# Causal attention: semaphore set for the rounded value tiles reduced; local renaming and line wrapping in head attention

A Trainium2 kernel in raw Bass, reviewed for correctness before it was run.

## The reference

~~~python
import numpy as np
import jax
import jax.numpy as jnp
def _softmax(x, axis=-1):
    return jax.nn.softmax(x, axis=axis)
def _gelu(x):
    return jax.nn.gelu(x, approximate=True)
def _silu(x):
    return jax.nn.silu(x)
def _sigmoid(x):
    return jax.nn.sigmoid(x)
def _layernorm(x, axis=-1, eps=1e-05):
    m = jnp.mean(x, axis=axis, keepdims=True)
    v = jnp.var(x, axis=axis, keepdims=True)
    return (x - m) / jnp.sqrt(v + eps)
def _scatter_add(tgt, idx, src, axis=0):
    return tgt.at[idx].add(src)
def _segment_sum(src, seg, n):
    return jax.ops.segment_sum(src, seg, n)
kernel_name = 'mk_prb_d1_jaxref_r4_27c7b6'
def setup_inputs(seed: int=0):
    np.random.seed(seed)
    _w = jnp.asarray
    def _L0_attn_setup():
        import jax, jax.numpy as jnp
        import numpy as np
        B, S, D = (4, 512, 256)
        key = jax.random.key(seed)
        k1, k2 = jax.random.split(key)
        x = jax.random.normal(k1, (B, S, D), dtype=jnp.float32)
        W = jax.random.normal(k2, (2 * D, D), dtype=jnp.float32) * 0.02
        return {'x': x, 'W': W}
    _L0_attn_in = _L0_attn_setup()
    def _L0_ffn_setup():
        import jax, jax.numpy as jnp
        import numpy as np
        D = 256
        H = 16
        DH = D // H
        DC = D // 4
        HID = 512
        G = 2
        EPG = 4
        E = G * EPG
        TOPK = 2
        EPS = 1e-06
        B, T = (2, 512)
        def _rope_sincos(t, dh):
            inv_freq = 1.0 / 10000.0 ** (jnp.arange(0, dh, 2, dtype=jnp.float32) / dh)
            ang = jnp.arange(t, dtype=jnp.float32)[:, None] * inv_freq[None, :]
            return (jnp.sin(ang), jnp.cos(ang))
        def _apply_rope(x, sin, cos):
            x1 = x[..., ::2]
            x2 = x[..., 1::2]
            r = jnp.stack([x1 * cos - x2 * sin, x1 * sin + x2 * cos], axis=-1)
            return r.reshape(x.shape)
        def _swiglu(x):
            a, b = jnp.split(x, 2, axis=-1)
            return jax.nn.silu(a) * b
        def _rmsnorm(x, w):
            return x * jax.lax.rsqrt(jnp.mean(x * x, axis=-1, keepdims=True) + EPS) * w
        key = jax.random.key(seed)
        ks = jax.random.split(key, 14)
        s = 0.02
        return {'src': jax.random.normal(ks[0], (B, T, D), jnp.float32), 'Wq': jax.random.normal(ks[1], (D, D), jnp.float32) * s, 'Wk_c': jax.random.normal(ks[2], (D, DC), jnp.float32) * s, 'Wv_c': jax.random.normal(ks[3], (D, DC), jnp.float32) * s, 'Wk': jax.random.normal(ks[4], (DC, D), jnp.float32) * s, 'Wv': jax.random.normal(ks[5], (DC, D), jnp.float32) * s, 'Wo': jax.random.normal(ks[6], (D, D), jnp.float32) * s, 'W_shared_in': jax.random.normal(ks[7], (D, 2 * HID), jnp.float32) * s, 'W_shared_out': jax.random.normal(ks[8], (HID, D), jnp.float32) * s, 'W1_shared': jax.random.normal(ks[9], (D, 2 * HID), jnp.float32) * s, 'W2_experts': jax.random.normal(ks[10], (E, HID, D), jnp.float32) * s, 'Wg_gate': jax.random.normal(ks[11], (D, G), jnp.float32) * s, 'We_gate': jax.random.normal(ks[12], (D, E), jnp.float32) * s, 'group_bias': jnp.zeros((G,), jnp.float32), 'expert_bias': jnp.zeros((E,), jnp.float32), 'norm1_w': jnp.ones((D,), jnp.float32), 'norm2_w': jnp.ones((D,), jnp.float32)}
    _L0_ffn_in = _L0_ffn_setup()
    _d = {'L0_attn_x': _L0_attn_in['x'], 'L0_attn_W': _L0_attn_in['W'], 'L0_ffn_Wq': _L0_ffn_in['Wq'], 'L0_ffn_Wk_c': _L0_ffn_in['Wk_c'], 'L0_ffn_Wv_c': _L0_ffn_in['Wv_c'], 'L0_ffn_Wk': _L0_ffn_in['Wk'], 'L0_ffn_Wv': _L0_ffn_in['Wv'], 'L0_ffn_Wo': _L0_ffn_in['Wo'], 'L0_ffn_W_shared_in': _L0_ffn_in['W_shared_in'], 'L0_ffn_W_shared_out': _L0_ffn_in['W_shared_out'], 'L0_ffn_W1_shared': _L0_ffn_in['W1_shared'], 'L0_ffn_W2_experts': _L0_ffn_in['W2_experts'], 'L0_ffn_Wg_gate': _L0_ffn_in['Wg_gate'], 'L0_ffn_We_gate': _L0_ffn_in['We_gate'], 'L0_ffn_group_bias': _L0_ffn_in['group_bias'], 'L0_ffn_expert_bias': _L0_ffn_in['expert_bias'], 'L0_ffn_norm1_w': _L0_ffn_in['norm1_w'], 'L0_ffn_norm2_w': _L0_ffn_in['norm2_w']}
    _x0 = _d['L0_attn_x']
    _d['L0_attn_x'] = jax.random.normal(jax.random.fold_in(jax.random.key(seed), 1), (4, 1024, 256), dtype=_x0.dtype)
    del _x0
    return _d
def reference(L0_attn_x, L0_attn_W, L0_ffn_Wq, L0_ffn_Wk_c, L0_ffn_Wv_c, L0_ffn_Wk, L0_ffn_Wv, L0_ffn_Wo, L0_ffn_W_shared_in, L0_ffn_W_shared_out, L0_ffn_W1_shared, L0_ffn_W2_experts, L0_ffn_Wg_gate, L0_ffn_We_gate, L0_ffn_group_bias, L0_ffn_expert_bias, L0_ffn_norm1_w, L0_ffn_norm2_w):
    def _L0_attn_ref(x, W):
        import jax, jax.numpy as jnp
        import numpy as np
        B, S, D = (4, 512, 256)
        d = x.shape[-1]
        kv = x @ W.T
        K, V = (kv[..., :d], kv[..., d:])
        n = x.shape[-2]
        causal = jnp.tril(jnp.ones((n, n), dtype=bool))
        mask = jnp.where(causal, jnp.float32(0.0), -jnp.inf).astype(x.dtype)
        scores = jnp.einsum('bqd,bkd->bqk', x, K) + mask
        attn = jax.nn.softmax(scores, axis=-1)
        return x + jnp.einsum('bqk,bkd->bqd', attn, V)
    def _L0_ffn_ref(src, Wq, Wk_c, Wv_c, Wk, Wv, Wo, W_shared_in, W_shared_out, W1_shared, W2_experts, Wg_gate, We_gate, group_bias, expert_bias, norm1_w, norm2_w):
        import jax, jax.numpy as jnp
        import numpy as np
        D = 256
        H = 16
        DH = D // H
        DC = D // 4
        HID = 512
        G = 2
        EPG = 4
        E = G * EPG
        TOPK = 2
        EPS = 1e-06
        B, T = (2, 512)
        def _rope_sincos(t, dh):
            inv_freq = 1.0 / 10000.0 ** (jnp.arange(0, dh, 2, dtype=jnp.float32) / dh)
            ang = jnp.arange(t, dtype=jnp.float32)[:, None] * inv_freq[None, :]
            return (jnp.sin(ang), jnp.cos(ang))
        def _apply_rope(x, sin, cos):
            x1 = x[..., ::2]
            x2 = x[..., 1::2]
            r = jnp.stack([x1 * cos - x2 * sin, x1 * sin + x2 * cos], axis=-1)
            return r.reshape(x.shape)
        def _swiglu(x):
            a, b = jnp.split(x, 2, axis=-1)
            return jax.nn.silu(a) * b
        def _rmsnorm(x, w):
            return x * jax.lax.rsqrt(jnp.mean(x * x, axis=-1, keepdims=True) + EPS) * w
        Bb, Tt, C = src.shape
        q = (src @ Wq).reshape(Bb, Tt, H, DH).transpose(0, 2, 1, 3)
        k = (src @ Wk_c @ Wk).reshape(Bb, Tt, H, DH).transpose(0, 2, 1, 3)
        v = (src @ Wv_c @ Wv).reshape(Bb, Tt, H, DH).transpose(0, 2, 1, 3)
        sin, cos = _rope_sincos(Tt, DH)
        q = _apply_rope(q, sin, cos)
        k = _apply_rope(k, sin, cos)
        attn = jnp.einsum('bhqd,bhkd->bhqk', q, k) / np.sqrt(DH).astype(np.float32)
        attn = jax.nn.softmax(attn, axis=-1)
        sa = jnp.einsum('bhqk,bhkd->bhqd', attn, v)
        sa = sa.transpose(0, 2, 1, 3).reshape(Bb, Tt, C) @ Wo
        x = _rmsnorm(src + sa, norm1_w)
        S = Bb * Tt
        flat = x.reshape(S, C)
        shared = _swiglu(flat @ W_shared_in) @ W_shared_out
        g_probs = jax.nn.softmax(flat @ Wg_gate + group_bias, -1)
        g_idx = jnp.argmax(g_probs, axis=-1)
        e_logits = flat @ We_gate + expert_bias
        e_group = jnp.arange(E) // EPG
        in_group = e_group[None, :] == g_idx[:, None]
        e_probs = jax.nn.softmax(jnp.where(in_group, e_logits, -jnp.inf), -1)
        g_prob = jnp.take_along_axis(g_probs, g_idx[:, None], axis=1)
        p_expert = e_probs * g_prob
        topv, topi = jax.lax.top_k(p_expert, TOPK)
        w = jnp.zeros((S, E), flat.dtype).at[jnp.arange(S)[:, None], topi].set(topv)
        h = _swiglu(flat @ W1_shared)
        routed = jnp.zeros_like(shared)
        for e in range(E):
            routed = routed + h @ W2_experts[e] * w[:, e:e + 1]
        out = x + (shared + routed).reshape(Bb, Tt, C)
        return _rmsnorm(out, norm2_w)
    x = L0_attn_x
    xn = _layernorm(x, axis=-1)
    x = x + _L0_attn_ref(xn, L0_attn_W) + _L0_ffn_ref(xn, L0_ffn_Wq, L0_ffn_Wk_c, L0_ffn_Wv_c, L0_ffn_Wk, L0_ffn_Wv, L0_ffn_Wo, L0_ffn_W_shared_in, L0_ffn_W_shared_out, L0_ffn_W1_shared, L0_ffn_W2_experts, L0_ffn_Wg_gate, L0_ffn_We_gate, L0_ffn_group_bias, L0_ffn_expert_bias, L0_ffn_norm1_w, L0_ffn_norm2_w)
    return x
_drawn_inputs = setup_inputs
def setup_inputs(seed=0):
    import zlib
    import numpy as np
    out = dict(_drawn_inputs(seed))
    spreads = {'L0_ffn_group_bias': (0.0, 0.8),
     'L0_ffn_expert_bias': (0.0, 0.8),
     'L0_ffn_norm1_w': (1.0, 0.2),
     'L0_ffn_norm2_w': (1.0, 0.2)}
    factors = {'L0_ffn_Wq': 8.0,
     'L0_ffn_Wk_c': 8.0,
     'L0_ffn_Wv_c': 8.0,
     'L0_ffn_Wk': 8.0,
     'L0_ffn_Wv': 8.0,
     'L0_ffn_Wo': 8.0,
     'L0_ffn_W_shared_in': 6.492,
     'L0_ffn_W_shared_out': 6.516,
     'L0_ffn_W1_shared': 8.0,
     'L0_ffn_W2_experts': 8.0,
     'L0_ffn_Wg_gate': 8.0,
     'L0_ffn_We_gate': 8.0}
    for name, (base, spread) in spreads.items():
        noise = np.random.default_rng([zlib.crc32(name.encode()), seed]).standard_normal(out[name].shape)
        drawn = base * np.exp(spread * noise) if base else spread * noise
        out[name] = jnp.asarray(drawn.astype(out[name].dtype))
    for name, factor in factors.items():
        out[name] = (out[name] * factor).astype(out[name].dtype)
    return out
~~~

## The kernel before

This version passed the check below.

Parts that the change does not touch are left out, as marked.

~~~python
import concourse.bass as bass
from concourse import mybir
from contextlib import ExitStack, contextmanager
F32 = mybir.dt.float32
BF16 = mybir.dt.bfloat16
F32R = mybir.dt.float32r
ACT = mybir.ActivationFunctionType
ALU = mybir.AluOpType
AX = mybir.AxisListType
P = 128
B, S, D = 4, 1024, 256
N = B * S
CH = 512
NCH = N // CH
TPC = CH // P
KD = D // P
H, DH = 16, 16
GH = 4
NG = H // GH
VW = 2 * DH
HID, E = 512, 8
EPG = 4
KH = HID // P
GATES = 2 + E
DC = D // 4
QT = S // P
LN_EPS, RMS_EPS = 1e-5, 1e-6
MASKED = -3.0e38
HI, LO = 0, 1
PASSES = ((HI, HI), (HI, LO), (LO, HI))
QTERM = (0, 0, 1, 0, 2, 1)
KTERM = (0, 1, 0, 2, 0, 1)
NT = len(QTERM)
DOTS = NT * DH
SHIFT = 3
@contextmanager
def stage_semaphores(nc):
    taken = []
    def take(name):
        taken.append(nc.alloc_semaphore(name))
# ... lines 41 to 50 left out
class HeadInputs:
    RING = 3
    AHEAD = RING - 1
    LOADS = 2 * NT
    def __init__(self, nc, ctx, q_d, k_d, vh_d):
        self.dram = (q_d, k_d, vh_d)
        self.q6, self.k6, self.vh = [], [], []
        self.values = ctx.enter_context(nc.sbuf_tensor("h_values", [P, QT, GH, DH], F32))
        for i in range(self.AHEAD):
            self.add_set(nc, ctx)
    def add_set(self, nc, ctx):
        i = len(self.vh)
        sb = lambda name, shape, dt: ctx.enter_context(nc.sbuf_tensor(f"{name}{i}", shape, dt))
# ... lines 64 to 89 left out
class Turning:
    LINKS = 9
    STORES = 6
    def __init__(self, nc, ctx, heads, q_d, k_d):
        sb = lambda name, shape, dt=F32: ctx.enter_context(nc.sbuf_tensor(name, shape, dt))
# ... lines 95 to 123 left out
def project(nc, x, w_kv_t, w_q, w_kc, w_vc, w_k, w_v, rope_cos, rope_sin,
            xn_d, xnT_d, kaT_d, va_d, vh_d, causal, turning):
    with ExitStack() as ctx:
        sb = lambda name, shape, dt=F32: ctx.enter_context(nc.sbuf_tensor(name, shape, dt))
# ... lines 128 to 151 left out
        ps = [ctx.enter_context(nc.psum_tensor(f"p_ps{i}", [P, 2, CH], F32)) for i in range(4)]
        T, KA, VA, Q, KVC, K, V = range(7)
        BANKS = {T: 0, KVC: 1, KA: 2, VA: 3, Q: 0, K: 1, V: 2}
# ... lines 155 to 173 left out
        LINKS = 3
        TURNS = NCH // 2
# ... lines 176 to 188 left out
        CAUSAL_FROM = NCH - 2
        passed = sem("p_passed")
        with nc.Block() as block:
            @block.gpsimd
            def _(pool):
# ... lines 194 to 198 left out
                def sine(it, s):
                    pool.wait_ge(sw_done[s], it + 1)
                    for j in range(2 * KD):
                        last = nc.gpsimd.tensor_tensor(swap[:, j, :], swap[:, j, :], sin[:, s, :], ALU.mult)
                    last.then_inc(sin_done[s], 1)
                def slot(it, s, c):
# ... lines 205 to 262 left out
            def _(act):
# ... lines 264 to 273 left out
                def take(it, s, j):
# ... lines 275 to 285 left out
                    if stored:
                        act.wait_ge(st[stored][s], it * 16)
                    nc.scalar.activation(dst, src, ACT.Copy).then_inc(taken[j][s], 1)
                def high(it, s):
                    act.wait_ge(rot_done[s], it + 1)
                    act.wait_ge(st["parts"][s], it * 96)
                    nc.scalar.activation(parts[s][:, 0, :, :], rot[:, :, :], ACT.Copy).then_inc(hi_done[s], 1)
                def middle(it, s):
                    act.wait_ge(rest_done[s], it + 1)
                    nc.scalar.activation(parts[s][:, 1, :, :], rest[:, :, :], ACT.Copy).then_inc(mid_done[s], 1)
                def slot(it, s, c):
                    if exists(c, 0):
# ... lines 298 to 320 left out
            def _(dve):
# ... lines 322 to 337 left out
                def norm(it, s):
                    n = it * 2 + s
                    dve.wait_ge(sd_done[s], it + 1)
                    link(nc.vector.reciprocal(rstd[:, :], sd[s][:, :]), n * LINKS + 3)
                    dve.wait_ge(st["xn"][s], it * 16)
                    dve.wait_ge(made[T][s], it)
                    for j in range(TPC):
                        ins = nc.vector.tensor_scalar(xn[s][:, j, :], xin[s][:, j, :], mv[:, j, 0:1],
                                                      rstd[:, j:j + 1], ALU.subtract, ALU.mult)
                    ins.then_inc(xn_done[s], 1)
                def turn(it, s, before):
# ... lines 349 to 353 left out
                    nc.vector.tensor_tensor(rot[:, :, :], qk[:, :, :],
                                            cos[:, s:s + 1, :].broadcast_to([P, 2 * KD, CH]), ALU.mult)
                    partners(it, s)
                def partners(it, s):
# ... lines 358 to 448 left out
class CausalInputs:
    LOADS = 4
# ... lines 451 to 454 left out
    def add_set(self, nc, ctx):
        s = len(self.sets)
        sb = lambda name, shape: ctx.enter_context(nc.sbuf_tensor(f"{name}{s}", shape, F32))
# ... lines 458 to 464 left out
def causal_attention(nc, inputs, ya_d, heads, turning):
    with ExitStack() as ctx:
        sb = lambda name, shape, dt=F32: ctx.enter_context(nc.sbuf_tensor(name, shape, dt))
# ... lines 468 to 478 left out
        pT = [[sb(f"a_pT{s}_{part}", [P, QT, P], F32R) for part in (HI, LO)] for s in range(2)]
        vp = [[sb(f"a_v{s}_{part}", [P, QT, D], F32R) for part in (HI, LO)] for s in range(2)]
        ya = two("a_ya", [P, D])
        sc = [ctx.enter_context(nc.psum_tensor(f"a_sc{i}", [P, S], F32)) for i in range(2)]
        tp = [ctx.enter_context(nc.psum_tensor(f"a_tp{i}", [P, 4, P], F32)) for i in range(2)]
        out = [ctx.enter_context(nc.psum_tensor(f"a_out{i}", [P, CH], F32)) for i in range(2)]
        const_set = sem("a_const_set")
        loaded = sems("a_loaded")
        heads_in = sem("a_heads_in")
        turning_links = sem("a_turning_links")
        parts_stored = sem("a_parts_stored")
        values_in = sem("a_values_in")
        values_spread = sem("a_values_spread")
        sum_ones_set = sem("a_sum_ones_set")
        passed = sem("a_passed")
        scored = sems("a_scored")
        masked = sems("a_masked")
        max_done = sems("a_max_done")
        exp_done = sems("a_exp_done")
        turned = sems("a_turned")
        turned_rounded = sems("a_turned_rounded")
        turned_out = sems("a_turned_out")
        v_rounded = sems("a_v_rounded")
        v_split = sems("a_v_split")
        v_used = sems("a_v_used")
        mixed = sems("a_mixed")
        inv_done = sems("a_inv_done")
        ya_done = sems("a_ya_done")
        ya_stored = sems("a_ya_stored")
        U = 2 * QT
        ORDER = [t for i in range(QT // 2) for t in (QT - 1 - i, i)]
        where = lambda u: (u // QT, ORDER[u % QT])
        GROUPS = [[(g, min(4, i + 1 - g)) for g in range(0, i + 1, 4)] for i in range(QT)]
        FIRST = [sum(len(GROUPS[where(v)[1]]) for v in range(u)) for u in range(U)]
        PER = FIRST[-1] + len(GROUPS[where(U - 1)[1]])
        assert PER % 2 == 0
        with nc.Block() as block:
            @block.gpsimd
            def _(pool):
                nc.gpsimd.memset(ident[:, :], 0.0).then_inc(const_set, 1)
                nc.gpsimd.memset(mask[:, :], 0.0).then_inc(const_set, 1)
                pool.wait_ge(const_set, 2)
                nc.gpsimd.affine_select(out=ident[:, :], in_=ident[:, :], compare_op=ALU.not_equal, fill=1.0,
                                        base=0, pattern=[[-1, P]], channel_multiplier=1).then_inc(const_set, 1)
                nc.gpsimd.affine_select(out=mask[:, :], in_=mask[:, :], compare_op=ALU.is_ge, fill=MASKED,
                                        base=0, pattern=[[-1, P]], channel_multiplier=1).then_inc(const_set, 1)
                turning.finish(pool, turning_links)
                for s in range(2):
                    turning.store(pool, (NCH - 2 + s) * CH, s, parts_stored)
                for n in range(HeadInputs.AHEAD):
                    heads.load(pool, n, n, heads_in)
                for n in range(HeadInputs.AHEAD):
                    nc.gpsimd.memset(heads.vh[n][:, :, :, :].rearrange("p j h w -> p (j h w)"), 1.0)\
                        .then_inc(sum_ones_set, 1)
                    pool.wait_ge(values_spread, n)
                    heads.load_values(pool, n // NG * S, n % NG * GH, values_in)
                    pool.wait_ge(values_in, (n + 1) * 16)
                    pool.wait_ge(sum_ones_set, n + 1)
# ... lines 537 to 558 left out
            def _(pe):
                pe.wait_ge(const_set, 4)
                with pe.Fori(0, B // 2) as it:
# ... lines 562 to 575 left out
                    for u in range(U):
                        s, i = where(u)
                        pe.wait_ge(exp_done[u % 2], it * (U // 2) + u // 2 + 1)
                        for g, (first, count) in enumerate(GROUPS[i]):
                            f = FIRST[u] + g
                            pe.wait_ge(turned_out[f % 2], it * (PER // 2) + f // 2)
                            for j in range(first, first + count):
                                ins = nc.tensor.transpose(tp[f % 2][:, j - first, :],
                                                          probs[u % 2][:, j * P:(j + 1) * P], ident[:, :])
                            ins.then_inc(turned[f % 2], 1)
                        if u + 2 < U:
                            score(u + 2)
                        pe.wait_ge(ya_done[u % 2], it * (U // 2) + u // 2)
                        if u % QT == 0:
                            pe.wait_ge(v_split[s], it + 1)
                        for g, (first, count) in enumerate(GROUPS[i]):
                            f = FIRST[u] + g
                            pe.wait_ge(turned_out[f % 2], it * (PER // 2) + f // 2 + 1)
                            for j in range(first, first + count):
                                for n, (left, right) in enumerate(PASSES):
                                    ins = nc.tensor.matmul(out[u % 2][:, 0:D], pT[u % 2][left][:, j, :],
                                                           vp[s][right][:, j, :], start=j == 0 and n == 0,
                                                           stop=j == i and n == len(PASSES) - 1)
                        ins.then_inc(mixed[u % 2], 1)
                        if u % QT == QT - 1:
                            pe.wait_ge(mixed[u % 2], it * (U // 2) + u // 2 + 1)
                            pe.sem_inc(v_used[s], 1)
            @block.scalar
            def _(act):
                with act.Fori(0, B // 2) as it:
                    for u in range(U):
                        s, i = where(u)
                        if u % QT == 0:
                            act.wait_ge(loaded[s], (it + s) * CausalInputs.LOADS * 16)
                            act.wait_ge(v_used[s], it)
                            nc.scalar.activation(vp[s][HI][:, :, :], va[s][:, :, :], ACT.Copy).then_inc(v_rounded[s], 1)
                        act.wait_ge(max_done[u % 2], it * (U // 2) + u // 2 + 1)
                        act.wait_ge(mixed[u % 2], it * (U // 2) + u // 2)
                        act.wait_ge(inv_done[u % 2], it * (U // 2) + u // 2)
                        nc.scalar.activation(probs[u % 2][:, 0:(i + 1) * P], sc[u % 2][:, 0:(i + 1) * P], ACT.Exp,
                                             bias=negm[u % 2][:, :], accum_out=rowsum[u % 2][:, :])\
                            .then_inc(exp_done[u % 2], 1)
                        for g, (first, count) in enumerate(GROUPS[i]):
                            f = FIRST[u] + g
                            act.wait_ge(turned[f % 2], it * (PER // 2) + f // 2 + 1)
                            nc.scalar.activation(pT[u % 2][HI][:, first:first + count, :], tp[f % 2][:, 0:count, :],
                                                 ACT.Copy).then_inc(turned_rounded[f % 2], 1)
            @block.vector
            def _(dve):
                dve.wait_ge(const_set, 4)
                with dve.Fori(0, B // 2) as it:
                    def maximum(u):
                        s, i = where(u)
                        dve.wait_ge(scored[u % 2], it * (U // 2) + u // 2 + 1)
                        diag = sc[u % 2][:, i * P:(i + 1) * P]
                        nc.vector.tensor_tensor(diag, diag, mask[:, :], ALU.add).then_inc(masked[u % 2], 1)
                        dve.wait_ge(masked[u % 2], it * (U // 2) + u // 2 + 1)
                        nc.vector.tensor_reduce(negm[u % 2][:, :], sc[u % 2][:, 0:(i + 1) * P], AX.X, ALU.max,
                                                negate=True).then_inc(max_done[u % 2], 1)
                    def finish(u):
                        s, i = where(u)
                        dve.wait_ge(mixed[u % 2], it * (U // 2) + u // 2 + 1)
                        dve.wait_ge(inv_done[u % 2], it * (U // 2) + u // 2 + 1)
                        dve.wait_ge(ya_stored[u % 2], (it * (U // 2) + u // 2) * 16)
                        nc.vector.scalar_tensor_tensor(ya[u % 2][:, :], out[u % 2][:, 0:D], inv[u % 2][:, :],
                                                       x[s][:, i, :], ALU.mult, ALU.add).then_inc(ya_done[u % 2], 1)
                    maximum(0)
                    maximum(1)
                    for u in range(U):
# ... lines 645 to 651 left out
                        dve.wait_ge(ya_done[u % 2], it * (U // 2) + u // 2)
                        nc.vector.reciprocal(inv[u % 2][:, :], rowsum[u % 2][:, :]).then_inc(inv_done[u % 2], 1)
                        for g, (first, count) in enumerate(GROUPS[i]):
                            f = FIRST[u] + g
# ... lines 656 to 665 left out
class FeedForwardWeights:
    def __init__(self, nc, ctx, w_o, ws_in, w1, w2, w_g, w_e, b_g, b_e, n1_w, n2_w):
        sb = lambda name, shape, dt=F32: ctx.enter_context(nc.sbuf_tensor(name, shape, dt))
# ... lines 669 to 675 left out
        self.shared = [sb(f"w_shared{part}", [P, KD, 2 * HID], F32R) for part in (HI, LO)]
        fan = lambda v: v.rearrange("(o n) -> o n", o=1).broadcast_to([P, v.shape[0]])
        part = lambda w: w.rearrange("(k p) m -> p k m", p=P)
        self.transfers = (
# ... lines 680 to 685 left out
class FirstChunk:
    def __init__(self, nc, ctx, ot_d, xn_d):
        sb = lambda name, shape: ctx.enter_context(nc.sbuf_tensor(name, shape, F32))
        self.dram = (ot_d, xn_d)
        self.val = sb("i_val", [P, KD, CH])
        self.tot = sb("i_tot", [P, KD, CH])
        self.saT = sb("i_saT", [P, KD, CH])
        self.xn = sb("i_xn", [P, TPC, D])
    VALUES = 4 * KD * 16
    def load_values(self, eng, c, signal):
        for m in range(KD):
            for g in range(2):
                src = self.dram[0][(c // 2) * NG + 2 * m + g, :, bass.ds((c % 2) * CH, CH)]\
                    .rearrange("(h w) t -> h w t", w=VW)
                at = slice(g * P // 2, (g + 1) * P // 2)
                eng.dma_start(self.val[at, m, :], src[:, 0:DH, :]).then_inc(signal, 16)
                eng.dma_start(self.tot[at, m, :], src[:, DH:VW, :]).then_inc(signal, 16)
    def load_xn(self, eng, c, signal):
        eng.dma_start(self.xn[:, :, :], self.dram[1][bass.ds(c * CH, CH), :].rearrange("(j p) d -> p j d", p=P))\
            .then_inc(signal, 16)
def head_attention(nc, inputs, ot_d, ffw, first_chunk):
    with ExitStack() as ctx:
        sb = lambda name, shape, dt=F32: ctx.enter_context(nc.sbuf_tensor(name, shape, dt))
        sem = ctx.enter_context(stage_semaphores(nc))
        sems = lambda name, n: [sem(f"{name}{i}") for i in range(n)]
        RING = HeadInputs.RING
        STEPS = B * NG
        TURNS = (STEPS - 2) // RING
        NQ = S // CH
        UNITS = NQ * QT
        FILLS = UNITS * GH
        ITEMS = GH * QT * NQ
        BANKS = 3
        PER = ITEMS // UNITS
        LEAD = 4
        EARLY = LEAD * PER
        HELD = PER
        PR = 2
        LOADS = HeadInputs.LOADS
        AHEAD = HeadInputs.AHEAD
        SPLIT = 5
        inputs.add_set(nc, ctx)
        q6, k6, vh = inputs.q6, inputs.k6, inputs.vh
        probs = [sb(f"h_p{i}", [P, GH, CH]) for i in range(PR)]
        outT = [sb(f"h_o{i}", [P, CH]) for i in range(NQ)]
        ident = sb("h_ident", [P, P])
        one = sb("h_one", [P, 1], BF16)
        halfmax = sb("h_halfmax", [P, ITEMS])
        negm = sb("h_negm", [P, GH * QT])
        mT = sb("h_mT", [GH * QT, P])
        mrest = sb("h_mrest", [GH * QT, P])
        mparts = sb("h_mparts", [GH * QT, SHIFT, P], BF16)
        bank = lambda name: ctx.enter_context(nc.psum_tensor(name, [P, CH], F32))
        sk = [bank(f"h_sk{i}") for i in range(BANKS)]
# ... lines 740 to 742 left out
        const_set = sem("h_const_set")
        ones_set = sem("h_ones_set")
        loaded = sems("h_loaded", RING)
        shifted = sems("h_shifted", RING)
# ... lines 747 to 762 left out
        spread_of = sems("h_spread_of", RING)
        inverted = sem("h_inverted")
        sa_made = sem("h_sa_made")
        others_in = sem("h_others_in")
# ... lines 767 to 777 left out
        with nc.Block() as block:
            @block.gpsimd
            def _(pool):
                nc.gpsimd.memset(vh[RING - 1][:, :, :, :].rearrange("p j h w -> p (j h w)"), 1.0)\
                    .then_inc(sum_ones_set, 1)
                pool.wait_ge(sum_ones_set, 1)
                nc.gpsimd.memset(one[:, :], 1.0).then_inc(const_set, 1)
                nc.gpsimd.memset(ident[:, :], 0.0).then_inc(const_set, 1)
                pool.wait_ge(const_set, 2)
# ... lines 787 to 801 left out
            def _(sp):
# ... lines 803 to 809 left out
                def shift(n, r):
                    wait.ge(m_split, n * SPLIT + SPLIT)
                    for j in range(SHIFT):
                        sp.dma_start(q6[r][DOTS + j:DOTS + j + 1, :, :].rearrange("p h t -> p (h t)"),
                                     mparts[:, j, :]).then_inc(shifted[r], 16)
                shift(0, 0)
                def step(it, place, n):
                    k = it * RING + place
                    if n == STEPS - 2:
                        for c in range(NQ):
                            sp.wait_ge(stored[c], (n - 1) * 16)
                        first_chunk.load_values(sp, 0, chunk_in)
                        first_chunk.load_xn(sp, 0, chunk_in)
                    if exists(n, RING - 1):
                        last = place + AHEAD - 1
# ... lines 825 to 830 left out
            def _(pe):
                pe.wait_ge(const_set, 3)
                def item(it, place, m):
# ... lines 834 to 836 left out
                    pe.wait_ge(item_max[f % BANKS], it * ITEMS + f // BANKS)
                    nc.tensor.matmul(sq[f % BANKS][:, :], q6[r][0:DOTS, h, i * P:(i + 1) * P],
                                     k6[r][0:DOTS, h, half * CH:(half + 1) * CH],
                                     start=True, stop=True).then_inc(item_scored, 1)
                def turn_maxima(it, place):
                    n = it * RING + place
                    pe.wait_ge(max_done, n + 1)
                    pe.wait_ge(m_split, n * SPLIT)
                    nc.tensor.transpose(pm[0:GH * QT, 0:P], negm[:, :], ident[:, :]).then_inc(m_turned, 1)
                def mix(it, place, w):
                    c, j = divmod(w, QT)
                    if j == 0:
                        pe.wait_ge(out_taken, (it * RING + place) * NQ + c)
                    if w == 0:
                        pe.wait_ge(spread_of[place % RING], it + place // RING + (place % RING >= AHEAD))
                    last = FILLS * place + GH * w + GH - 1
                    for b in range(BANKS):
                        f = last - (last - b) % BANKS
                        pe.wait_ge(exp_done[b], it * FILLS + f // BANKS + 1)
                    for h in range(GH):
                        ins = nc.tensor.matmul(po[h * VW:(h + 1) * VW, :], vh[place % RING][:, j, h, :],
                                               probs[w % PR][:, h, :], start=j == 0, stop=j == QT - 1)
                    ins.then_inc(pv_done[w % PR], 1)
                def unit(it, place, w, n):
# ... lines 861 to 865 left out
                    if early and w == UNITS - LEAD and exists(n, 2):
                        times = it + of // RING + (of % RING >= HeadInputs.AHEAD)
                        pe.wait_ge(loaded[of % RING], times * LOADS * 16)
                    for h in range(GH):
                        f = FILLS * place + GH * w + h
                        r = place % RING
                        pe.wait_ge(exp_done[f % BANKS], it * FILLS + f // BANKS)
                        nc.tensor.matmul(sk[f % BANKS][:, :], k6[r][0:DOTS + SHIFT, h, j * P:(j + 1) * P],
                                         q6[r][0:DOTS + SHIFT, h, c * CH:(c + 1) * CH],
                                         start=True, stop=True).then_inc(scored, 1)
                        if exists(n, 1 + early):
                            item(it, of, (w + LEAD) % UNITS * PER + h)
                def step(it, place, n):
# ... lines 879 to 885 left out
                    mix(it, place, UNITS - 1)
                assert PER == GH and HELD == PER
                for m in range(ITEMS):
                    item(0, 0, m)
# ... lines 890 to 892 left out
                for m in range(HELD, EARLY):
                    item(0, 1, m)
                pe.wait_ge(ones_set, RING)
                unit(0, 0, 0, 0)
                steps(pe, step)
            @block.scalar
            def _(act):
                def fill(it, place, g):
                    w, h = divmod(g, GH)
                    if h == 0:
                        act.wait_ge(pv_done[w % PR], (it * RING + place) * (UNITS // PR) + w // PR)
# ... lines 904 to 907 left out
                def take_out(n, c):
                    w = (c + 1) * QT - 1
                    act.wait_ge(pv_done[w % PR], n * (UNITS // PR) + w // PR + 1)
                    act.wait_ge(stored[c], n * 16)
                    nc.scalar.activation(outT[c][:, :], po[:, :], ACT.Copy).then_inc(out_taken, 1)
                def store(n, c):
                    act.wait_ge(out_taken, n * NQ + c + 1)
                    act.dma_start(ot_d[n, :, c * CH:(c + 1) * CH], outT[c][:, :]).then_inc(stored[c], 16)
                TAKE = GH + 1
                SPREAD = FILLS // 2 - 2
                def step(it, place, n):
                    k = it * RING + place
                    for g in range(TAKE + 1, FILLS + TAKE + 1):
                        if g < FILLS:
                            fill(it, place, g)
                        elif exists(n, 1):
                            fill(it, place + 1, g - FILLS)
                        for c in range(NQ):
                            done = (c + 1) * QT * GH
                            if g == done + TAKE - 1:
                                take_out(k, c)
                            if g == done + TAKE:
                                store(k, c)
                        if g == SPREAD and exists(n, AHEAD):
                            r = (place + AHEAD) % RING
                            act.wait_ge(values_in, (k + 1) * 16)
                            nc.scalar.activation(inputs.places(r), inputs.values[:, :, :, :], ACT.Copy)\
                                .then_inc(spread_of[r], 1)
                act.wait_ge(const_set, 3)
                for keys in k6:
                    nc.scalar.activation(keys[DOTS:P, :, :].rearrange("p h t -> p (h t)"),
                                         one[DOTS:P, :].broadcast_to([P - DOTS, GH * S]), ACT.Copy).then_inc(ones_set, 1)
                act.wait_ge(sum_ones_set, 1)
                for g in range(TAKE + 1):
                    fill(0, 0, g)
                steps(act, step)
                for c in range(NQ):
                    act.wait_ge(stored[c], STEPS * 16)
            @block.vector
            def _(dve):
                def maxima(it, place, first, end):
                    if first == 0:
                        dve.wait_ge(max_done, it * RING + place)
                    for m in range(first, end):
                        f = ITEMS * place + m
                        dve.wait_ge(item_scored, it * (RING * ITEMS) + f + 1)
                        nc.vector.tensor_reduce(halfmax[:, m:m + 1], sq[f % BANKS][:, :], AX.X, ALU.max)\
                            .then_inc(item_max[f % BANKS], 1)
                def larger(it, place):
                    last = ITEMS * place + ITEMS - 1
                    for b in range(BANKS):
                        f = last - (last - b) % BANKS
                        dve.wait_ge(item_max[b], it * ITEMS + f // BANKS + 1)
                    dve.wait_ge(m_turned, it * RING + place)
                    nc.vector.tensor_reduce(negm[:, :], halfmax[:, :].rearrange("p (t a) -> p t a", a=NQ),
                                            AX.X, ALU.max, negate=True).then_inc(max_done, 1)
                def split(it, place, stage):
# ... lines 965 to 971 left out
                    if stage == 0:
                        ins = nc.vector.tensor_copy(mT[:, :], pm[0:GH * QT, 0:P])
                    elif stage == 1:
                        ins = nc.vector.tensor_copy(mparts[:, 0, :], mT[:, :])
# ... lines 976 to 979 left out
                    else:
                        ins = nc.vector.tensor_tensor(mparts[:, 2, :], mrest[:, :], mparts[:, 1, :], ALU.subtract)
                    ins.then_inc(m_split, 1)
                def split_among(it, place, more):
                    for stage in range(SPLIT):
                        if more:
                            maxima(it, place + 1, HELD + stage, HELD + stage + 1)
                        split(it, place, stage)
                    if more:
                        maxima(it, place + 1, HELD + SPLIT, EARLY)
                def step(it, place, n):
                    if exists(n, 1):
                        maxima(it, place + 1, EARLY, ITEMS)
                        larger(it, place + 1)
                    if exists(n, 2):
                        maxima(it, place + 2, 0, HELD)
                    if exists(n, 1):
                        split_among(it, place + 1, exists(n, 2))
                maxima(0, 0, 0, ITEMS)
                larger(0, 0)
                maxima(0, 1, 0, HELD)
                split_among(0, 0, True)
                steps(dve, step)
                dve.wait_ge(chunk_in, FirstChunk.VALUES + 16)
                one = first_chunk
                nc.vector.reciprocal(one.tot[:, :, :], one.tot[:, :, :]).then_inc(inverted, 1)
                dve.wait_ge(inverted, 1)
                nc.vector.tensor_tensor(one.saT[:, :, :], one.val[:, :, :], one.tot[:, :, :], ALU.mult)\
                    .then_inc(sa_made, 1)
                dve.wait_ge(sa_made, 1)
def feed_forward(nc, inputs, heads, ya_d, ffw, ws_out, out):
    with ExitStack() as ctx:
        sb = lambda name, shape, dt=F32: ctx.enter_context(nc.sbuf_tensor(name, shape, dt))
        sem = ctx.enter_context(stage_semaphores(nc))
        sems = lambda name, n=2: [sem(f"{name}{s}") for s in range(n)]
        two = lambda name, shape, dt=F32: [sb(f"{name}{s}", shape, dt) for s in range(2)]
        R = GATES
        TURNS = NCH // 2 - 1
        wo, wr, bias, n1, n2 = ffw.out, ffw.gate, ffw.bias, ffw.n1, ffw.n2
        w2s = ffw.experts
        w_in = {"routed": ffw.routed, "shared": ffw.shared}
        wso = [sb(f"f_wso{part}", [P, KH, D], F32R) for part in (HI, LO)]
        ident = heads.spare_values(1)[:, 0:P]
        before = heads.spare_values(1)[:, P:P + E * E].rearrange("p (o n) -> p o n", o=1)
        val, tot, saT, xn = inputs.val, inputs.tot, inputs.saT, inputs.xn
        tiles = lambda i, n: heads.spare(i).rearrange("p (s m n) -> p s m n", s=2, n=n)
        ya = [tiles(0, D)[:, s] for s in range(2)]
        x1 = [tiles(1, D)[:, s] for s in range(2)]
        scratch = heads.spare(2)
        sil = [scratch[:, s * CH:(s + 1) * CH] for s in range(2)]
        sq, sq2 = (scratch[:, 2 * CH + s * D:2 * CH + (s + 1) * D] for s in range(2))
        gt, ge = (scratch[:, 3 * CH + s * D:3 * CH + (s + 1) * D].rearrange("p (t e j) -> p t e j", t=TPC, e=E)
# ... lines 1032 to 1059 left out
        pair = [ctx.enter_context(nc.psum_tensor(f"f_pair{i}", [P, 2, CH], F32)) for i in range(2)]
        ob = [ctx.enter_context(nc.psum_tensor(f"f_ob{i}", [P, CH], F32)) for i in range(4)]
        FILLS = 3 + 2 * KH
        OUTS = E // 2 + 1
# ... lines 1064 to 1070 left out
        SA = KH
# ... lines 1072 to 1095 left out
        FIRST, STEP = 27, 41
        passed = sem("f_passed")
        with nc.Block() as block:
# ... lines 1099 to 1101 left out
            WO, XT, GATE, HIDDEN = 0, 1, 2, 3
# ... lines 1103 to 1163 left out
            VALUES = FirstChunk.VALUES
# ... lines 1165 to 1168 left out
            def _(pe):
# ... lines 1170 to 1172 left out
                def out_projection(it, place):
                    pe.wait_ge(sa_done, (it * 2 + place) * SA)
                    ps = begin(it, place, WO)
                    for j in range(TPC):
                        for k in range(KD):
                            ins = nc.tensor.matmul(ps[:, j // 2, (j % 2) * D:(j % 2 + 1) * D],
                                                   saT[:, k, j * P:(j + 1) * P], wo[:, k, :],
                                                   start=k == 0, stop=k == KD - 1)
                    ins.then_inc(made, 1)
# ... lines 1182 to 1251 left out
            def _(act):
# ... lines 1253 to 1261 left out
                def take_turned(it, place):
# ... lines 1263 to 1265 left out
                    act.wait_ge(x1_split, n)
                    nc.scalar.activation(x1T[:, :, :], pair[pair_at(place, XT)][:, :, :], ACT.Copy).then_inc(used, 1)
                    act.wait_ge(used, uses(it, place, XT) + 1)
                    nc.scalar.activation(x1p[HI][:, :, :], x1T[:, :, :], ACT.Copy).then_inc(x1_rounded, 1)
                def hidden(it, place):
                    n = it * 2 + place
                    act.wait_ge(logits, n + 1)
                    nc.scalar.activation(ex[:, :, :], exs[:, :, :], ACT.Exp).then_inc(exped, 1)
                    def first_part(f):
                        act.wait_ge(free[pair_at(place, HIDDEN + f)], uses(it, place, HIDDEN + f) + 1)
                        nc.scalar.activation(h[HI][:, f, :], whole[f % 2], ACT.Copy).then_inc(h_rounded, 1)
                    for f in range(2 * KH):
                        act.wait_ge(made, fills(it, place, HIDDEN + f) + 1)
# ... lines 1279 to 1311 left out
            def _(dve):
# ... lines 1313 to 1320 left out
                def head(it, place, q, link):
                    if q == 0:
                        dve.wait_ge(values_in, (it * 2 + place) * VALUES)
                    at = (slice(None), q // 2, slice(q % 2 * (CH // 2), (q % 2 + 1) * (CH // 2)))
                    link(nc.vector.reciprocal(tot[at], tot[at]))
                    nc.vector.tensor_tensor(saT[at], val[at], tot[at], ALU.mult).then_inc(sa_done, 1)
                def residual(it, place, link):
                    s = place % 2
# ... lines 1329 to 1335 left out
                def normalise(it, place, link):
                    n = it * 2 + place
                    s = place % 2
                    dve.wait_ge(squared, n * TPC + TPC)
                    nc.vector.tensor_scalar(ms[:, :], ss[:, :], 1.0 / D, RMS_EPS, ALU.mult, ALU.add)\
                        .then_inc(ms_done, 1)
                    dve.wait_ge(sd_done, n + 1)
                    link(nc.vector.reciprocal(rstd[:, :], sd[:, :]))
                    for j in range(TPC):
                        ins = nc.vector.scalar_tensor_tensor(x1[s][:, j, :], x1[s][:, j, :], rstd[:, j:j + 1], n1[:, :],
                                                             ALU.mult, ALU.mult)
                    ins.then_inc(x1_done[s], 1)
                def route(it, place, link):
# ... lines 1349 to 1351 left out
                    nc.vector.tensor_tensor(lg[:, :, :], ps[:, 0, 0:TPC * R].rearrange("p (j r) -> p j r", r=R),
                                            bias[:, :, :].broadcast_to([P, TPC, R]), ALU.add)\
                        .then_inc(free[pair_at(place, GATE)], 1)
                    dve.wait_ge(free[pair_at(place, GATE)], done)
# ... lines 1356 to 1366 left out
                def weigh(it, place, link):
# ... lines 1368 to 1393 left out
                    nc.vector.scalar_tensor_tensor(wt[s][:, :, :], rank[:, :, :], 2.0, pe_[:, :, :],
                                                   ALU.is_lt, ALU.mult).then_inc(routed[s], 1)
                def split_turned(it, place):
                    dve.wait_ge(x1_rounded, it * 2 + place + 1)
# ... lines 1398 to 1409 left out
                def sums(it, place, j, link):
# ... lines 1411 to 1413 left out
                    for g in range(OUTS):
                        b, used = out_at(it, place, j, g)
                        dve.wait_ge(tile_made, (it * 2 + place) * TPC * OUTS + OUTS * j + g + 1)
                        if g < OUTS - 1:
# ... lines 1418 to 1420 left out
                            nc.vector.scalar_tensor_tensor(
                                x1[s][:, j, :], ob[b][:, D:2 * D], wt[s][:, j, 2 * g + 1:2 * g + 2],
                                x1[s][:, j, :], ALU.mult, ALU.add).then_inc(tile_free[b], 1)
                        else:
                            nc.vector.tensor_tensor(x1[s][:, j, :], ob[b][:, 0:D], x1[s][:, j, :], ALU.add)\
# ... lines 1426 to 1475 left out
def layer(nc, x, w_kv_t, w_q, w_kc, w_vc, w_k, w_v, w_o, ws_in, ws_out, w1, w2, w_g, w_e, b_g, b_e, n1_w, n2_w,
          rope_cos, rope_sin, out):
    dram = lambda name, shape, dt=F32: nc.dram_tensor(name, shape, dt, kind="Internal").ap()
# ... lines 1479 to 1509 left out
_INS = ["L0_attn_x", "L0_attn_W", "L0_ffn_Wq", "L0_ffn_Wk_c", "L0_ffn_Wv_c", "L0_ffn_Wk", "L0_ffn_Wv", "L0_ffn_Wo",
        "L0_ffn_W_shared_in", "L0_ffn_W_shared_out", "L0_ffn_W1_shared", "L0_ffn_W2_experts", "L0_ffn_Wg_gate",
        "L0_ffn_We_gate", "L0_ffn_group_bias", "L0_ffn_expert_bias", "L0_ffn_norm1_w", "L0_ffn_norm2_w"]
def kernel(**inputs):
# ... lines 1514 to 1522 left out
    args = [nc.dram_tensor(n, a.shape, mybir.dt.from_np(a.dtype), kind="ExternalInput").ap()
            for n, a in arrays.items()]
    out = nc.dram_tensor("out_dram", (B, S, D), F32, kind="ExternalOutput").ap()
# ... lines 1526 to 1529 left out
~~~

## The change

The causal attention stage keeps rounded copies of the values in `vp[s]`, one set per batch element of a trip. ScalarE refreshes them once the tensor engine has finished with the previous trip's copies. The change drops the dedicated `v_used` semaphores and the tensor engine's wait and increment for them, and relies on the `mixed` counts that ScalarE already waits for. In head attention, the alias `one` for the first chunk becomes `chunk`, so that it no longer shares a name with the constant tile, and one long line is wrapped.

~~~diff
--- before.py
+++ after.py
@@ -499,9 +499,8 @@
         turned_rounded = sems("a_turned_rounded")
         turned_out = sems("a_turned_out")
         v_rounded = sems("a_v_rounded")
         v_split = sems("a_v_split")
-        v_used = sems("a_v_used")
         mixed = sems("a_mixed")
         inv_done = sems("a_inv_done")
         ya_done = sems("a_ya_done")
         ya_stored = sems("a_ya_stored")
@@ -596,19 +595,15 @@
                                     ins = nc.tensor.matmul(out[u % 2][:, 0:D], pT[u % 2][left][:, j, :],
                                                            vp[s][right][:, j, :], start=j == 0 and n == 0,
                                                            stop=j == i and n == len(PASSES) - 1)
                         ins.then_inc(mixed[u % 2], 1)
-                        if u % QT == QT - 1:
-                            pe.wait_ge(mixed[u % 2], it * (U // 2) + u // 2 + 1)
-                            pe.sem_inc(v_used[s], 1)
             @block.scalar
             def _(act):
                 with act.Fori(0, B // 2) as it:
                     for u in range(U):
                         s, i = where(u)
                         if u % QT == 0:
                             act.wait_ge(loaded[s], (it + s) * CausalInputs.LOADS * 16)
-                            act.wait_ge(v_used[s], it)
                             nc.scalar.activation(vp[s][HI][:, :, :], va[s][:, :, :], ACT.Copy).then_inc(v_rounded[s], 1)
                         act.wait_ge(max_done[u % 2], it * (U // 2) + u // 2 + 1)
                         act.wait_ge(mixed[u % 2], it * (U // 2) + u // 2)
                         act.wait_ge(inv_done[u % 2], it * (U // 2) + u // 2)
@@ -935,9 +930,10 @@
                                 .then_inc(spread_of[r], 1)
                 act.wait_ge(const_set, 3)
                 for keys in k6:
                     nc.scalar.activation(keys[DOTS:P, :, :].rearrange("p h t -> p (h t)"),
-                                         one[DOTS:P, :].broadcast_to([P - DOTS, GH * S]), ACT.Copy).then_inc(ones_set, 1)
+                                         one[DOTS:P, :].broadcast_to([P - DOTS, GH * S]), ACT.Copy)\
+                        .then_inc(ones_set, 1)
                 act.wait_ge(sum_ones_set, 1)
                 for g in range(TAKE + 1):
                     fill(0, 0, g)
                 steps(act, step)
@@ -1000,12 +996,12 @@
                 maxima(0, 1, 0, HELD)
                 split_among(0, 0, True)
                 steps(dve, step)
                 dve.wait_ge(chunk_in, FirstChunk.VALUES + 16)
-                one = first_chunk
-                nc.vector.reciprocal(one.tot[:, :, :], one.tot[:, :, :]).then_inc(inverted, 1)
+                chunk = first_chunk
+                nc.vector.reciprocal(chunk.tot[:, :, :], chunk.tot[:, :, :]).then_inc(inverted, 1)
                 dve.wait_ge(inverted, 1)
-                nc.vector.tensor_tensor(one.saT[:, :, :], one.val[:, :, :], one.tot[:, :, :], ALU.mult)\
+                nc.vector.tensor_tensor(chunk.saT[:, :, :], chunk.val[:, :, :], chunk.tot[:, :, :], ALU.mult)\
                     .then_inc(sa_made, 1)
                 dve.wait_ge(sa_made, 1)
 def feed_forward(nc, inputs, heads, ya_d, ffw, ws_out, out):
     with ExitStack() as ctx:
~~~

## The check

The check is the build for the chip, then a run in the instruction-level simulator with its race detector on. The run must end, and the outputs must be finite and agree with the reference within bounds. The ways it can end:

A. it passes
B. a data race: two accesses to the same memory (SBUF, PSUM or DRAM) that nothing orders, a PSUM bank conflict among them
C. a semaphore race: a wait that different increments can meet, or an increment or clear that is not ordered with a wait and can change what the wait sees
D. deadlock or hang: instructions wait on each other for ever, whether the build finds the cycle, the simulator stops, or the run times out
E. NaN or inf turns up in an output or on the way
F. wrong values: finite, but they differ from the reference by more than the check allows
G. a read of memory that was never written or still holds another tile's data, or an access out of bounds
H. the build refuses the kernel: no space, an operand or instruction that the hardware rules do not allow, or a check of the builder such as low-precision accumulation
I. the chip stops the program with an error

## The review, before the run

**Riskiest place: reuse of `vp[s]` across the two trips of `Fori(0, B // 2)`.** `QT` is 8 and `U` is 16. Units 0 to 7 read `vp[0]` and units 8 to 15 read `vp[1]`. ScalarE rewrites `vp[s][HI]` at u = 0 and u = 8. The deleted `act.wait_ge(v_used[s], it)` placed that write after the previous trip's last matmul on the same set. Something else must now do so.

- **`vp[0]`, trip 1, u = 0.** The write precedes that unit's own `mixed` wait, so an order through `mixed` must come from trip 0.
  - ScalarE runs `act.wait_ge(mixed[u % 2], it * (U // 2) + u // 2)` in every unit.
  - At trip 0, u = 8 it waits for `mixed[0] >= 4`, which units 0, 2, 4 and 6 supply.
  - At u = 9 it waits for `mixed[1] >= 4`, which units 1, 3, 5 and 7 supply.
  - All eight readers of `vp[0]` are therefore finished well before trip 1.
- **`vp[1]`, trip 1, u = 8.** Its last reader is unit 15 of trip 0.
  - In trip 1, u = 0 waits for `mixed[0] >= 8`, covering units 8 to 14 of even number.
  - u = 1 waits for `mixed[1] >= 8`, covering units 9 to 15 of odd number.
  - Both waits precede u = 8 in ScalarE's program.
- **First use in trip 0.** The old wait was for 0, so nothing is lost.

`mixed` is incremented by the last matmul of a unit, `ins.then_inc(mixed[u % 2], 1)`. The Trainium skill's page "TensorE: Matmul & The Clock Gate" says matmuls start and end in program order, so this increment covers the unit's earlier reads. The reuse of `pT` already depends on the same fact.

**`vp[s][LO]`.** The DVE lines that write it are not shown. The low part is a remainder that needs the HI part, and `v_rounded` exists to signal that part, so the write should follow ScalarE's write and its `mixed` waits. DVE also waits for `mixed` itself in every `finish(u)`. PE's read of the new data is still gated by `pe.wait_ge(v_split[s], it + 1)`.

**The tensor engine's removed self-wait.** After units 7 and 15, PE now runs on while its last matmuls are in flight.
- `out[u % 2]` is still guarded by `ya_done`, and `tp` by `turned_out`.
- The next trip's scores go to `sc`, in other banks: `sc` takes four, `tp` two and `out` two, which is all eight.
- PE has already waited for `exp_done` of units 14 and 15 before it can score units 0 and 1 again.

**End of stage.** The last `mixed` increments are consumed by DVE's `finish(14)` and `finish(15)`, which wait for 16 on each semaphore. No increment is left loose when the stage ends. The last reads of `vp` are over by the same waits.

**Deadlock.** Only waits, and the increments that served them, were removed. No remaining visible wait needs `v_used`. A leftover use in an omitted line would be a name error at build. The definition, the increment and one wait are all deleted, and the omitted DVE lines have a natural gate in `v_rounded`.

**Head attention.** `one = first_chunk` was local to the vector function. ScalarE's `one[DOTS:P, :]` always resolved to the `h_one` tile, and still does. `chunk` collides with no visible name. The order of `inverted`, `sa_made` and `chunk_in` is unchanged. The wrapped line is the same expression with a legal continuation.

**Numerics, shapes and memory.** No operand, dtype, shape or allocation changes, and one pair of semaphores is freed.

The place that deserves the least trust is `vp[0]` at trip 1, u = 0, because its order through `mixed` comes from waits in the previous trip. The counts close it.

Chances: A 95%, B 2%, C 0.5%, D 0.5%, E 0.2%, F 0.5%, G 0.3%, H 0.8%, I 0.2%.

Forecast: A.

## The result

The version passed the check.

## Which parts matter

Each of these was run through the same check:

- the change without its part at lines 939 to 939 (from `one[DOTS:P, :].broadcast_to([P - DOTS, GH * S]), ACT.Copy).then_inc(on`) of the kernel before: passed the check
- the change without its part at lines 1004 to 1007 (from `one = first_chunk`) of the kernel before: passed the check

## Why

The removed semaphores were redundant. The order they gave to the reuse of `vp[s]` was already implied by waits that ScalarE makes on `mixed`.

**`vp[0]`.** `QT` is 8 and `U` is 16, so units 0 to 7 read `vp[0]` and units 8 to 15 read `vp[1]`. ScalarE waits in every unit:

`act.wait_ge(mixed[u % 2], it * (U // 2) + u // 2)`

In trip 0 this asks for `mixed[0] >= 4` at u = 8, which means units 0, 2, 4 and 6. At u = 9 it asks for `mixed[1] >= 4`, which means units 1, 3, 5 and 7. All readers of `vp[0]` are finished before ScalarE reaches u = 0 of trip 1, where it writes `vp[0][HI]` ahead of that unit's own `mixed` wait. At that moment the latest `mixed` waits passed are those of u = 14 and u = 15, both for 7, so they do not cover units 14 and 15. The `turned` waits of u = 15 do place unit 14's matmuls earlier, since PE issues them before unit 15's transposes. Unit 15 may still be running, but it reads `vp[1]`.

**`vp[1]`.** Its last readers are units 14 and 15 of trip 0. ScalarE waits for 8 on `mixed[0]` at u = 0 of trip 1 and for 8 on `mixed[1]` at u = 1. The rewrite comes at u = 8, after both.

**The signal.** `ins.then_inc(mixed[u % 2], 1)` sits on the last matmul of a unit. The Trainium skill's page "PSUM — Partial Sum Buffer" says that an increment attached to an engine instruction fires on completion, while the sequencer alone does not wait for work in flight. That explains why the old `pe.sem_inc(v_used[s], 1)` needed the self-wait before it, and why both could go together.

**The low parts.** PE passes `pe.wait_ge(v_split[s], it + 1)` before the first matmul on a set. A `mixed` count from that set therefore also implies that the split was signalled. The next write of `vp[s][LO]` inherits the order if it waits for `v_rounded`. Its code is among the lines left out, so this link is inferred from the semaphore's name and from the pass.

**PE without the self-wait.** `out[u % 2]` is still held by `ya_done`, and `tp` by `turned_out`. `sc`, `tp` and `out` take 4, 2 and 2 banks, so none is shared.

**Slips that would have broken it (not run).** With one `vp` set instead of two, the latest `mixed` waits before the write at u = 8 of trip 0 would be those of u = 6 and u = 7, for 3 each. ScalarE's `turned` waits at u = 7 would still cover unit 6, whose matmuls PE issues before unit 7's transposes, but unit 7 could still be reading: a data race.

**Head attention.** The alias was local to the vector function and the long line was only wrapped. The version passed with either part left out, so neither is needed for the pass. No run isolates the removal of `v_used`. Every version of the change that was run contains that removal and passed the check, and the counts above give the reason.

## On a chip

The counts rest on PE's matmuls completing in issue order, so that one increment on the last matmul covers a unit's earlier reads. The Trainium skill's page "TensorE: Matmul & The Clock Gate" reports that order from traces. Nothing shown runs this kernel on a chip, so the actual overlap of ScalarE's rounding with PE's last units there is open.

## The review in hindsight

The forecast was right. The deciding step was to look past the unit that does the write and find the order in the previous trip: "At trip 0, u = 8 it waits for `mixed[0] >= 4`" and the same at u = 9. The `vp[1]` case was worked out with the same care, and trip 0 was checked as well.

One link was left unstated. If the omitted split code reads `vp[s][HI]`, ScalarE's rewrite in trip 1 must also follow that read. The deleted wait covered it by way of `v_split` and PE, and the `mixed` waits cover it by the same route, since `pe.wait_ge(v_split[s], it + 1)` precedes the matmuls that raise `mixed`. The review treated `v_split` only as a gate for PE's reads. The conclusion does not change.

The statement that `finish(14)` and `finish(15)` take up the last increments relies on calls in the omitted lines. The shown definition does give 16 for each.

## What to carry to other kernels

When a change drops a semaphore, list every access it ordered, and for each one find a wait that the writing engine has already passed, with its number, including waits from the previous trip. Two buffer sets can make such older waits sufficient, so recount if the number of sets or the place of the write changes. Check that the surviving increment is attached to the instruction that does the work or, as here, to the last matmul behind it, or that it follows a wait for that work, since a sequencer increment alone does not signal completion.
